# A change to a kernel

A Trainium2 kernel in raw Bass. Each change is traced through the code before it is run; then its result is given, and at the end why.

## The inputs

The reference program's inputs, by name, type and shape:

~~~text
L0_attn_x: float32 [4, 1024, 128]
L0_attn_w_qkv: float32 [384, 128]
L0_attn_b_qkv: float32 [384]
L0_attn_w_lepe: float32 [128, 1, 3]
L0_attn_b_lepe: float32 [128]
L0_ffn_g_shared: float32 [128]
L0_ffn_W1_s: float32 [2, 128, 512]
L0_ffn_b1_s: float32 [2, 512]
L0_ffn_W2_s: float32 [2, 512, 128]
L0_ffn_b2_s: float32 [2, 128]
L0_ffn_g_routed: float32 [128]
L0_ffn_W1_r: float32 [8, 128, 512]
L0_ffn_b1_r: float32 [8, 512]
L0_ffn_W2_r: float32 [8, 512, 128]
L0_ffn_b2_r: float32 [8, 128]
L0_ffn_centroids: float32 [128, 8]
~~~

## The kernel

This version passes the check below. Parts that the changes do not touch are left out, as marked.

~~~python
import concourse.bass as bass
from concourse import mybir
from contextlib import ExitStack
P = 128
C = 128
B, T = 4, 1024
NTOK = B * T
TILES = NTOK // P
BT = T // P
H, D = 16, 8
HG, J = 4, 4
GF = J * D
HID = 512
HT = HID // P
ES, ER = 2, 8
E = ES + ER
CH = 512
NCH = NTOK // CH
CT = CH // P
SCALE = float(D) ** -0.5
# ... lines 21 to 26 left out
AX = mybir.AxisListType
def wait_apart(eng, sem, value, passed):
    eng.wait_ge(sem, value)
    eng.sem_inc(passed, 1)
class Chain:
    def __init__(self, eng, sem, base=0, passed=None):
        self.eng, self.sem, self.base, self.n, self.passed = eng, sem, base, 0, passed
    def did(self, ins):
        ins.then_inc(self.sem, 1)
        self.n += 1
        return ins
    def settle(self, apart=False):
        self.eng.wait_ge(self.sem, self.base + self.n)
        if apart:
            self.eng.sem_inc(self.passed, 1)
def prologue(nc, keep, ffn, io, psum):
    QT = BT
    STEPS = 4
    with ExitStack() as ctx:
        def sb(name, shape, dt=F32):
            return ctx.enter_context(nc.sbuf_tensor(name, shape, dt))
        def sem(name):
            return ctx.enter_context(nc.semaphore(name))
# ... lines 50 to 82 left out
        passed = sem("p_passed")
# ... lines 84 to 90 left out
        own = sem("p_own")
# ... lines 92 to 101 left out
        xnT_out = sem("p_xnT_out")
        xrT_full = sem("p_xrT_full")
        xrT_out = sem("p_xrT_out")
# ... lines 105 to 114 left out
        def _(sp):
            x_v = io["x"].rearrange("b (t p) c -> b p t c", p=P)
            for i in range(2):
                sp.dma_start(x_q[i][:, :, :], x_v[i, :, :, :]).then_inc(x_in[i], 16)
                if i == 0:
                    sp.dma_start(ident[:, :], io["ident"]).then_inc(const_in, 16)
                    sp.dma_start(gains[:, :], io["gains"]).then_inc(const_in, 16)
                    sp.dma_start(cent[:, :], io["cent"]).then_inc(const_in, 16)
                    sp.dma_start(rank[:, :, :], io["rank"]).then_inc(const_in, 16)
            sp.dma_start(w1_in[0][:, :], io["w1"][:, 0, :]).then_inc(w1_ld[0], 16)
            sp.dma_start(w1_in[1][:, :], io["w1"][:, 1, :]).then_inc(w1_ld[1], 16)
            for i in range(2):
                sp.wait_ge(xn_ok, QT * (i + 1))
                sp.dma_start(x_q[i][:, :, :], x_v[2 + i, :, :, :]).then_inc(x_in[i], 16)
            with sp.Fori(1, E // 2) as pair:
                for i in range(2):
                    wait_apart(sp, w1_used, pair * 2 + i - 1, passed)
                    sp.dma_start(w1_in[i][:, :], io["w1"][:, bass.ds(pair * 2 + i, 1), :]
                                 .rearrange("p a n -> p (a n)")).then_inc(w1_ld[i], 16)
            sp.wait_ge(gateT_ok, 1)
            for h in range(2):
                sp.dma_start(io["gate_scratch"][h * P:(h + 1) * P, :], gateT[:, h, :]).then_inc(gateT_st, 16)
            sp.wait_ge(gateT_st, 32)
        @block.gpsimd
        def _(pool):
            for i in range(2):
                pool.dma_start(w2_in[i][:, :], io["w2"][:, i, :]).then_inc(w2_ld[i], 16)
            def split_pair(pair, more):
                for i in range(2):
# ... lines 144 to 146 left out
                    wait_apart(pool, w2_ld[i], 16 * (pair + 1), passed)
# ... lines 148 to 150 left out
                    if more:
                        wait_apart(pool, w2_used, e + 1, passed)
                        pool.dma_start(w2_in[i][:, :], io["w2"][:, bass.ds(e + 2, 1), :]
                                       .rearrange("p a n -> p (a n)")).then_inc(w2_ld[i], 16)
            with pool.Fori(0, E // 2 - 1) as pair:
                split_pair(pair, True)
# ... lines 157 to 162 stand in the diff
                    own_steps = Chain(dve, own, b * STEPS, passed)
                    dve.wait_ge(x_in[i], 16 * (pair + 1))
                    for t in range(QT):
                        last = nc.vector.bn_stats(st[:, t, :], x_q[i][:, t, :])
                    own_steps.did(last)
                    own_steps.settle(apart=True)
                    for t in range(QT):
                        last = nc.vector.bn_aggr(mv[:, t, :], st[:, t, :])
                    own_steps.did(last)
# ... lines 172 to 190 left out
                    for h in range(2):
# ... lines 192 to 195 left out
                        nc.vector.tensor_tensor(ffn["xrl"][:, cols], tr_r[h][:, :],
                                                ffn["xrh"][:, cols].bitcast(F32), ALU.subtract).then_inc(xrT_out, 1)
# ... lines 198 to 219 left out
            for k in range(2):
                src = score if k == 0 else left
                r.did(nc.vector.reduce_max(best[:, :], src[:, :, :], axis=AX.X))
                r.settle()
                r.did(nc.vector.tensor_tensor(hit[:, :, :], src[:, :, :], wide(best[:, :]), ALU.is_ge))
# ... lines 225 to 227 left out
                r.did(nc.vector.reduce_max(best[:, :], hit[:, :, :], axis=AX.X))
# ... lines 229 to 239 left out
            nc.vector.tensor_tensor(gate[:, :, :], gate[:, :, :], wide(rtotal[:, :]), ALU.mult).then_inc(gate_ok, 1)
            dve.wait_ge(gateT_full, 2)
# ... lines 242 to 247 stand in the diff
                    act.wait_ge(var_ok, b + 1)
                    nc.scalar.activation(sd[:, :], var_eps[:, :], ACT.Sqrt).then_inc(sd_ok, 1)
# ... lines 250 to 255 left out
                    for h in range(2):
                        act.wait_ge(xnT_full, 2 * b + h + 1 + 4)
                        nc.scalar.activation(xnT[:, bass.ds(b * T + h * CH, CH)], tr_n[h][:, :],
                                             ACT.Copy).then_inc(xnT_out, 1)
            act.wait_ge(logit_ok, 1)
            nc.scalar.activation(th[:, :, :], logit[:, 0:TILES * ER].rearrange("p (t e) -> p t e", e=ER),
                                 ACT.Tanh, scale=0.5).then_inc(th_ok, 1)
        @block.tensor
        def _(pe):
            pe.wait_ge(const_in, 64)
            pe.sem_inc(xnT_full, 4)
            with pe.Fori(0, B // 2) as pair:
                for i in range(2):
# ... lines 269 to 287 stand in the diff
            last.then_inc(logit_ok, 1)
            pe.wait_ge(gate_ok, 1)
# ... lines 290 to 293 left out
def experts(nc, keep, ffn, io, psum):
    NQ = E * HT
    NY = 1 + ER
    LAG = 3
    HB = 4
    TAIL_AT, CONV_AT = 10, 22
    with ExitStack() as ctx:
        def sb(name, shape, dt=F32):
            return ctx.enter_context(nc.sbuf_tensor(name, shape, dt))
        def sem(name):
            return ctx.enter_context(nc.semaphore(name))
# ... lines 305 to 326 left out
        passed = sem("f_passed")
# ... lines 328 to 337 left out
        pool_own = sem("f_pool_own")
        tail_ok = sem("f_tail_ok")
        aux_full = sem("f_aux_full")
# ... lines 341 to 343 left out
        rest_st = sem("f_rest_st")
# ... lines 345 to 347 left out
        conv_ok = sem("f_conv_ok")
# ... lines 349 to 359 left out
        def _(sp):
            for dst, src in ((b1, "b1"), (b2, "b2"), (wv, "wv"), (cols, "cols")):
                sp.dma_start(dst[:, :], io[src]).then_inc(const_in, 16)
            gate_v = io["gate_scratch"].rearrange("(c t e) n -> c e t n", t=CT, e=ER)
            x_v = io["x"].rearrange("b (h t p) c -> (b h) p t c", p=P, t=CT)
            rest_v = io["rest_scratch"].rearrange("(c t p) n -> c p t n", p=P, t=CT)
            def load_x(c):
                sp.dma_start(x_c[:, :, :], x_v[bass.ds(c, 1), :, :, :].rearrange("a p t c -> p (a t) c"))\
                  .then_inc(x_c_in, 16)
            def store_rest(c):
                wait_apart(sp, rest_ok, c + 1, passed)
                sp.dma_start(rest_v[bass.ds(c, 1), :, :, :].rearrange("a p t c -> p (a t) c"), rest[:, :, :])\
                  .then_inc(rest_st, 16)
            def body(c, par, tail):
                for y in range(1, NY):
                    wait_apart(sp, y_out, c * NY + (y if y <= 2 else y + 1), passed)
                    src = gate_v[bass.ds(c, 1), y - 1, :, :]
                    sp.dma_start(gates[gate_slot(y)][:, :].rearrange("p (t n) -> p t n", n=P),
                                 src.broadcast_to([P, CT, P])).then_inc(gates_in[gate_slot(y)], 16)
# ... lines 379 to 391 stand in the diff
                toks = bass.ds(c * CH, CH)
                m = slice(ht * P, (ht + 1) * P)
                bank = hid_ps[q % HB]
                pe.wait_ge(gelu_ok, c * NQ + q + 1)
                nc.tensor.matmul(bank[:, :], ffn["w1h"][:, e, m], ffn["xrh"][:, toks], start=True, stop=False)
                nc.tensor.matmul(bank[:, :], ffn["w1h"][:, e, m], ffn["xrl"][:, toks], start=False, stop=False)
                nc.tensor.matmul(bank[:, :], ffn["w1l"][:, e, m], ffn["xrh"][:, toks], start=False, stop=True)\
                  .then_inc(hid_full, 1)
            def down(c, par, q):
                e, ht = q // HT, q % HT
                y = max(0, e - ES + 1)
                first, last = q in (0, *range(ES * HT, NQ, HT)), ht == HT - 1 and e >= ES - 1
                bank = y_ps[(par + y) % 2]
                m = slice(ht * P, (ht + 1) * P)
# ... lines 406 to 412 left out
            def tail_transposes(c):
                pe.wait_ge(tail_ok, c + 1)
                pe.wait_ge(v_ok, 2 * (c // 2) + 2)
                for bank, src in ((aux[0], silu_g), (aux[1], lepe_g)):
                    for t in range(CT):
                        last = nc.tensor.transpose(bank[:, t * P:(t + 1) * P], src[:, t * P:(t + 1) * P], ident[:, :])
                    last.then_inc(aux_full, 1)
            def v_product(b, after):
                pe.wait_ge(silu_out, after)
                pe.wait_ge(rest_ok, after)
# ... lines 423 to 436 left out
            tail_transposes(NCH - 1)
        @block.scalar
        def _(act):
            act.sem_inc(gelu_ok, HB)
            act.wait_ge(const_in, 64)
            def tanh_part(c, par):
# ... lines 443 to 449 stand in the diff
                for q in range(NQ):
                    act.wait_ge(hid_full, c * NQ + q + 1)
# ... lines 452 to 456 left out
                    if q == TAIL_AT + 1 and tail:
                        silu_part(c - 1)
# ... lines 459 to 465 stand in the diff
            tanh_part(NCH - 1, 1)
            silu_part(NCH - 1)
        @block.vector
# ... lines 469 to 474 stand in the diff
            nc.vector.tensor_tensor(b2s[:, :], b2[:, 0:1], b2[:, 1:2], ALU.add).then_inc(ready, 1)
            dve.wait_ge(ready, 2)
# ... lines 477 to 483 left out
            def output(c, par, y):
                dve.wait_ge(down_ok, c * NQ + (ES + y) * HT + HB)
                bank = y_ps[(par + y) % 2]
                if y == 0:
                    nc.vector.scalar_tensor_tensor(acc[par][:, :], bank[:, :], b2s[:, 0:1],
                                                   xnT[:, bass.ds(c * CH, CH)], ALU.add, ALU.add)\
# ... lines 490 to 493 left out
                if y > 2 or not (type(c) is int and c == 0):
                    dve.wait_ge(acc_ok, c * ER + y - 2)
# ... lines 496 to 504 stand in the diff
                dve.wait_ge(v_ok, 2 * b + 2)
                dve.wait_ge(tail_ok, tails)
# ... lines 507 to 512 left out
                nc.vector.scalar_tensor_tensor(lepe[:, :], v_pad[:, 2:T + 2], cols[:, 2:3], lepe[:, :],
                                               ALU.mult, ALU.add).then_inc(conv_ok, 1)
# ... lines 515 to 526 left out
            rest_part(NCH - 1)
        @block.gpsimd
        def _(pool):
# ... lines 530 to 534 left out
            def tail_part(c, par):
                wait_apart(pool, tanh_ok, c + 1, passed)
# ... lines 537 to 547 stand in the diff
                if tail:
# ... lines 549 to 552 left out
            tail_part(NCH - 1, 1)
def attention(nc, keep, io, psum):
    N = B * HG
    KT = T // P
# ... lines 557 to 570 stand in the diff
        def sem(name):
            return ctx.enter_context(nc.semaphore(name))
# ... lines 573 to 576 left out
        cosine = sb("cosine", [P, KT, D // 2])
        sine = sb("sine", [P, KT, D // 2])
        pre = sb("pre", [P, KT, W])
        expd = sb("expd", [P, KT, 2 * GF])
        feat = sb("feat", [P, KT, 2 * J, D])
        rope = [sb(f"rope{i}", [P, KT, 2 * J, D // 2]) for i in range(4)]
        turned = sb("turned", [P, KT, 2 * J, D])
        stage = [sb(f"stage{i}", [P, KT, 2 * J, ROWS], F32R) for i in range(2)]
        v_raw = [sb(f"v_raw{i}", [P, KT, J, D]) for i in range(2)]
        v_st = [sb(f"v_st{i}", [P, KT, J, ROWS]) for i in range(2)]
        k_raw = [sb(f"k_raw{i}", [P, T], F32R) for i in range(2)]
        q_raw = [sb(f"q_raw{i}", [P, T], F32R) for i in range(2)]
# ... lines 589 to 603 stand in the diff
        passed = sem("a_passed")
# ... lines 605 to 610 left out
        pool_own = sem("a_pool_own")
        front_ok = sem("a_front_ok")
        raw_ok = sem("a_raw_ok")
        qmask_in = [sem(f"a_qmask_in{i}") for i in range(2)]
# ... lines 615 to 620 stand in the diff
        s_full = sem("a_s_full")
        exp_ok = sem("a_exp_ok")
        pv_ok = sem("a_pv_ok")
        pv_out = sem("a_pv_out")
        rsum_ok = sem("a_rsum_ok")
        attn_ok = sem("a_attn_ok")
        res_ok = sem("a_res_ok")
# ... lines 628 to 630 left out
        block = ctx.enter_context(nc.Block())
        def items(eng, body):
            for n in (-2, -1, 0):
                body(n, n % 2)
# ... lines 635 to 652 stand in the diff
            if f:
                out += [(AT_QKV[h], "qkv", h) for h in range(2)]
            if a:
                out += [(AT_SHIFT1, "shift", 1)]
            if a:
                out += [(SLOTS // 2 + 5, "out", 0)]
            if m:
# ... lines 660 to 667 stand in the diff
        @block.sync
        def _(sp):
            for dst, src in ((w_all, "wqkv"), (bias, "bqkv"), (cosine, "cosine"), (sine, "sine")):
                sp.dma_start(dst[:, :, :], io[src]).then_inc(const_in, 16)
            rest_v = io["rest_scratch"].rearrange("(b t p) (g f) -> p b g t f", p=P, t=KT, f=GF)
            out_v = io["out"].rearrange("b (h t p) (g f) -> p b g h t f", p=P, t=CT, f=GF)
            def body(n, par):
# ... lines 675 to 681 stand in the diff
                if m:
                    wait_apart(sp, raw_ok, 4 * (n + 2), passed)
                    if a:
                        sp.wait_ge(s_full, SLOTS * n)
# ... lines 686 to 705 stand in the diff
            items(sp, body)
            for h in range(2):
# ... lines 708 to 713 stand in the diff
            pool.wait_ge(const_in, 64)
            def front(f, par, base):
                own = Chain(pool, pool_own, base, passed)
                if not (type(f) is int and f < 2):
                    wait_apart(pool, pre_ok, 2 * (f - 1), passed)
                nc.gpsimd.tensor_copy(x_cur[par][:, :], xnT[:, bass.ds((f // HG) * T, T)]).then_inc(cur_ok, 1)
                nc.gpsimd.tensor_copy(w_cur[par][:, :], w_all[:, bass.ds(f % HG, 1), :]
                                      .rearrange("p a n -> p (a n)")).then_inc(cur_ok, 1)
                pool.wait_ge(exp_f_ok, f + 1)
                wait_apart(pool, pre_ok, 2 * (f + 1), passed)
                qk = pre[:, :, 0:2 * GF]
                flat = feat[:, :, :, :].rearrange("p t j d -> p t (j d)")
                own.did(nc.gpsimd.tensor_scalar(flat, qk, 0.0, None, ALU.max))
                own.did(nc.gpsimd.tensor_scalar(expd[:, :, :], expd[:, :, :], 1.0, None, ALU.min))
                nc.gpsimd.tensor_copy(v_raw[par][:, :, :, :].rearrange("p t j d -> p t (j d)"),
                                      pre[:, :, 2 * GF:W]).then_inc(front_ok, 1)
                own.settle()
                own.did(nc.gpsimd.tensor_tensor(flat, flat, expd[:, :, :], ALU.add))
                own.settle()
                cos_w = cosine[:, :, :].rearrange("p t (a d) -> p t a d", a=1).broadcast_to([P, KT, 2 * J, D // 2])
                sin_w = sine[:, :, :].rearrange("p t (a d) -> p t a d", a=1).broadcast_to([P, KT, 2 * J, D // 2])
                even, odd = feat[:, :, :, 0:D:2], feat[:, :, :, 1:D:2]
                for dst, src, table in ((0, even, cos_w), (1, odd, sin_w), (2, even, sin_w), (3, odd, cos_w)):
                    own.did(nc.gpsimd.tensor_tensor(rope[dst][:, :, :, :], src, table, ALU.mult))
                own.settle()
                own.did(nc.gpsimd.tensor_tensor(turned[:, :, :, 0:D:2], rope[0][:, :, :, :], rope[1][:, :, :, :],
                                                ALU.subtract))
                own.did(nc.gpsimd.tensor_tensor(turned[:, :, :, 1:D:2], rope[2][:, :, :, :], rope[3][:, :, :, :],
                                                ALU.add))
                own.settle(apart=True)
                if not (type(f) is int and f < 2):
                    wait_apart(pool, q_sh_ok, 2 * (f - 1), passed)
                st = stage[par]
                own.did(nc.gpsimd.tensor_copy(st[:, :, :, HI0:D].rearrange("p t j d -> p (t j) d"),
                                              turned[:, :, :, :].rearrange("p t j d -> p (t j) d")))
                own.did(nc.gpsimd.tensor_copy(st[:, :, 0:J, THIRD:THIRD + D], turned[:, :, 0:J, :]))
                own.did(nc.gpsimd.tensor_copy(st[:, :, J:2 * J, SECOND:SECOND + D], turned[:, :, J:2 * J, :]))
                own.settle()
                nc.gpsimd.tensor_tensor(st[:, :, 0:J, SECOND:SECOND + D], turned[:, :, 0:J, :],
                                        st[:, :, 0:J, HI0:D].bitcast(F32), ALU.subtract).then_inc(front_ok, 1)
                nc.gpsimd.tensor_tensor(st[:, :, J:2 * J, THIRD:THIRD + D], turned[:, :, J:2 * J, :],
                                        st[:, :, J:2 * J, HI0:D].bitcast(F32), ALU.subtract).then_inc(front_ok, 1)
# ... lines 756 to 764 stand in the diff
                own.did(nc.gpsimd.tensor_tensor(stage[par][:, ts, 0:J, SHIFT + 1:SHIFT + 2], src,
                                                hi.bitcast(F32), ALU.subtract))
                own.settle()
                pool.sem_inc(shift_ok, 1)
                assert own.n == POOL_MAX
            def values(m, par):
                if not (type(m) is int and m < 2):
                    pool.wait_ge(pv_ok, GROUPS * (m - 1) + 2)
                wait_apart(pool, front_ok, 3 * m + 1, passed)
                nc.gpsimd.tensor_copy(v_st[par][:, :, :, 0:D].rearrange("p t j d -> p (t j) d"),
                                      v_raw[par][:, :, :, :].rearrange("p t j d -> p (t j) d")).then_inc(v_st_ok, 1)
            def combine(n, par, h, base):
                own = Chain(pool, pool_own, base, passed)
                pool.wait_ge(attn_ok, 2 * n + h + 1)
                pool.wait_ge(rest_in[par], 16 * (n // 2 + 1))
                if not (type(n) is int and n == 0):
                    pool.wait_ge(res_st[h], 16 * n)
                a_v = attn[h][:, :, :, :].rearrange("p t j d -> p t (j d)")
                gate = silu_t[:, bass.ds((n // HG) * KT + h * CT, CT), bass.ds((n % HG) * GF, GF)]
                own.did(nc.gpsimd.tensor_tensor(result[h][:, :, :], a_v, gate, ALU.mult))
# ... lines 785 to 798 stand in the diff
                if f:
                    front(n + 2, par, base)
                    base = base + POOL_FRONT
                if m:
                    values(n + 1, 1 - par)
                if a:
                    combine(n, par, 0, base)
                    base = base + POOL_OUT
# ... lines 807 to 814 stand in the diff
            pe.wait_ge(ready, 5)
            pe.sem_inc(pv_ok, 2)
            def score(n, par, s):
                qh, kt, j = s // (KT * J), s // J % KT, s % J
                if s == 0:
                    pe.wait_ge(kmask_in[par], 16 * J * (n // 2 + 1))
# ... lines 821 to 827 stand in the diff
                if g == 0:
# ... lines 829 to 850 stand in the diff
                        pe.wait_ge(cur_ok, 2 * (n + 3))
                    if kind in "kq":
                        pe.wait_ge(front_ok, 3 * (n + 3))
# ... lines 854 to 860 stand in the diff
                        if kind == "qkv":
                            last = nc.tensor.matmul(bank[:, t * W:(t + 1) * W], x_cur[par][:, tile * P:(tile + 1) * P],
                                                    w_cur[par][:, :], start=True, stop=True)
                            continue
                        if kind == "out":
                            src = pv_sb[:, t * P:(t + 1) * P]
                        else:
                            st = stage[par if kind != "shift" or part == 1 else 1 - par]
                            heads = slice(J, 2 * J) if kind == "k" else slice(0, J)
                            src = st[:, tile, heads, :].rearrange("p j r -> p (j r)").bitcast(F32)
                        last = nc.tensor.transpose(bank[:, t * P:(t + 1) * P], src, ident[:, :])
# ... lines 872 to 897 stand in the diff
                    if kind == "qkv" and part == 1:
                        act.wait_ge(pre_ok, 2 * (n + 3))
                        nc.scalar.activation(expd[:, :, :], pre[:, :, 0:2 * GF], ACT.Exp).then_inc(exp_f_ok, 1)
                    if kind in ("k", "q", "shift"):
                        act.wait_ge(round_full, r + 1)
# ... lines 903 to 909 stand in the diff
                        nc.scalar.activation(dst[:, part * CH:(part + 1) * CH], bank[:, :], ACT.Copy)\
                          .then_inc(q_sh_ok if kind == "shift" else raw_ok, 1)
                        done = (2 * (n + (part == 0)) + part + 1) if kind == "shift" \
                            else 4 * (n + 2) + 2 * (kind == "q") + part + 1
                        act.wait_ge(q_sh_ok if kind == "shift" else raw_ok, done)
# ... lines 915 to 928 stand in the diff
                nc.vector.memset(stage[i][:, :, :, SHIFT:ROWS].bitcast(F32), 0.0).then_inc(ready, 1)
            nc.vector.memset(q_mask[0][:, :, :].bitcast(F32), 0.0)
            for i in range(2):
                nc.vector.memset(k_mask[i][:, :, :].bitcast(F32), 0.0)
            dve.wait_ge(ready, 3)
            for i in range(2):
# ... lines 935 to 945 stand in the diff
                        dve.wait_ge(round_full, r + 1)
                        f = n + 2
                        if part == 0 and not (type(n) is int and n < -1):
                            dve.wait_ge(front_ok, 3 * f)
                        wide = bias[:, bass.ds(f % HG, 1), :].broadcast_to([P, CT, W])
                        nc.vector.tensor_tensor(pre[:, part * CT:(part + 1) * CT, :],
                                                bank[:, 0:CT * W].rearrange("p (t w) -> p t w", w=W),
                                                wide, ALU.add).then_inc(pre_ok, 1)
                        dve.wait_ge(pre_ok, 2 * f + part + 1)
                        dve.sem_inc(round_free, 1)
                    if kind == "out":
# ... lines 957 to 980 stand in the diff
    with ExitStack() as ctx:
        keep = {
            "ident": ctx.enter_context(nc.sbuf_tensor("ident", [P, P], F32)),
            "xnT": ctx.enter_context(nc.sbuf_tensor("xnT", [P, NTOK], F32)),
            "silu_t": ctx.enter_context(nc.sbuf_tensor("silu_t", [P, TILES, C], F32)),
# ... lines 986 to 988 left out
        with ExitStack() as c2:
            psum = [c2.enter_context(nc.psum_tensor(f"ps{i}", [P, 512], F32)) for i in range(8)]
            ffn = {k: c2.enter_context(nc.sbuf_tensor(k, [P, NTOK], F32R)) for k in ("xrh", "xrl")}
            ffn |= {k: c2.enter_context(nc.sbuf_tensor(k, [P, E, HID], F32R)) for k in ("w1h", "w1l", "w2h", "w2l")}
# ... lines 993 to 1001 stand in the diff
    import concourse.bacc as bacc
# ... lines 1003 to 1042 left out
~~~

## The check

Each version is built for the chip and then run in the instruction-level simulator with its race detector on. The run must end, and the outputs must be finite and agree with the reference within bounds. A version can fail by a data race, a semaphore race, a deadlock, NaN or inf, wrong values, a read of memory that it has not written, or a refusal by the build. The simulator fills memory that was never written with NaN and refuses most reads of bytes that still belong to an earlier tile. The race detector takes semaphore waits and drains, with what follows from them, as order. Queue order serves between TensorE's matmuls and transposes, except in the row-tile case below; on another engine it does not order a compute instruction's write after an earlier compute instruction's read, whatever the distance. It also counts as data races, when nothing orders them, two engines on one PSUM bank and 32-partition quadrant, reads included; two matmuls from different row tiles of one tiling mode into one bank and quadrant; and two Pool instructions in which different Q7 cores both read or both write the same 16 partitions, the cores being counted from each operand's start partition. A wait on an engine's compute instruction covers its earlier compute instructions. Most reads of SBUF or PSUM bytes last written under another tensor's name are refused, padding included.

## Change 1, to the kernel above

~~~diff
--- before.py
+++ after.py
@@ -157,6 +157,7 @@
             split_pair(E // 2 - 1, False)
         @block.vector
         def _(dve):
+            dve.sem_inc(xrT_out, 2)
             with dve.Fori(0, B // 2) as pair:
                 for i in range(2):
                     b = pair * 2 + i
@@ -242,6 +243,7 @@
             nc.vector.tensor_copy(gateT[:, :, :].rearrange("p h n -> p (h n)"), tr_g[:, 0:2 * P]).then_inc(gateT_ok, 1)
         @block.scalar
         def _(act):
+            act.sem_inc(xnT_out, 2)
             with act.Fori(0, B // 2) as pair:
                 for i in range(2):
                     b = pair * 2 + i
@@ -269,19 +271,19 @@
                     b = pair * 2 + i
                     for h in range(2):
                         pe.wait_ge(xn_ok, QT * b + 4 * (h + 1))
-                        pe.wait_ge(xnT_out, 2 * b)
+                        pe.wait_ge(xnT_out, 2 * b + 2)
                         for k in range(4):
                             last = nc.tensor.transpose(tr_n[h][:, k * P:(k + 1) * P], xn_q[i][:, 4 * h + k, :],
                                                        ident[:, :])
                         last.then_inc(xnT_full, 1)
                     for h in range(2):
                         pe.wait_ge(xr_ok, QT * b + 4 * (h + 1))
-                        pe.wait_ge(xrT_out, 2 * b)
+                        pe.wait_ge(xrT_out, 2 * b + 2)
                         for k in range(4):
                             last = nc.tensor.transpose(tr_r[h][:, k * P:(k + 1) * P], xr_q[i][:, 4 * h + k, :],
                                                        ident[:, :])
                         last.then_inc(xrT_full, 1)
-            pe.wait_ge(xnT_out, 2 * B)
+            pe.wait_ge(xnT_out, 2 * B + 2)
             for t in range(TILES):
                 last = nc.tensor.matmul(logit[:, t * ER:(t + 1) * ER], xnT[:, t * P:(t + 1) * P], cent[:, :],
                                         start=True, stop=True)
@@ -379,13 +381,15 @@
                     if y == 4 and tail:
                         store_rest(c - 1)
                         load_x(c)
+            sp.sem_inc(rest_st, 16)
             load_x(0)
             chunks(sp, body)
             store_rest(NCH - 1)
-            sp.wait_ge(rest_st, 16 * NCH)
+            sp.wait_ge(rest_st, 16 * (NCH + 1))
         @block.tensor
         def _(pe):
             pe.sem_inc(down_ok, HB)
+            pe.sem_inc(aux_full, 2)
             pe.wait_ge(const_in, 64)
             def up(c, q):
                 e, ht = q // HT, q % HT
@@ -443,7 +447,7 @@
                 act.wait_ge(acc_ok, (c + 1) * ER)
                 nc.scalar.activation(tanh_g[:, :], acc[par][:, :], ACT.Tanh, scale=0.5).then_inc(tanh_ok, 1)
             def silu_part(c):
-                act.wait_ge(aux_full, 2 * c + 1)
+                act.wait_ge(aux_full, 2 * c + 1 + 2)
                 nc.scalar.activation(silu_t[:, bass.ds(c * CT, CT), :],
                                      aux[0][:, :].rearrange("p (t n) -> p t n", n=P), ACT.Copy).then_inc(silu_out, 1)
             def body(c, par, tail):
@@ -459,7 +463,7 @@
                     if q == CONV_AT + 1 and par == 0:
                         for h in range(2):
                             act.wait_ge(v_full, c + h + 1)
-                            act.wait_ge(conv_ok, c // 2)
+                            act.wait_ge(conv_ok, c // 2 + 1)
                             nc.scalar.activation(v_pad[:, 1 + h * CH:1 + (h + 1) * CH], aux[h][:, :],
                                                  ACT.Identity, bias=cols[:, 4:5]).then_inc(v_ok, 1)
             chunks(act, body)
@@ -469,6 +473,7 @@
         def _(dve):
             dve.sem_inc(split_ok, 2)
             dve.sem_inc(y_out, 2)
+            dve.sem_inc(conv_ok, 1)
             nc.vector.memset(v_pad[:, 0:1], 0.0)
             nc.vector.memset(v_pad[:, T + 1:T + 2], 0.0).then_inc(ready, 1)
             dve.wait_ge(const_in, 64)
@@ -496,9 +501,9 @@
                 nc.vector.scalar_tensor_tensor(gated[slot][:, :], bank[:, :], b2[:, ES + y - 1:ES + y],
                                                gates[slot][:, :], ALU.add, ALU.mult).then_inc(y_out, 1)
             def rest_part(c):
-                dve.wait_ge(aux_full, 2 * c + 2)
+                dve.wait_ge(aux_full, 2 * c + 2 + 2)
                 dve.wait_ge(x_c_in, 16 * (c + 1))
-                dve.wait_ge(rest_st, 16 * c)
+                dve.wait_ge(rest_st, 16 * (c + 1))
                 nc.vector.tensor_tensor(rest[:, :, :], aux[1][:, :].rearrange("p (t n) -> p t n", n=P),
                                         x_c[:, :, :], ALU.add).then_inc(rest_ok, 1)
             def convolve(b, tails):
@@ -537,11 +542,10 @@
                 own = Chain(pool, pool_own, 2 * c)
                 own.did(nc.gpsimd.tensor_scalar(tanh_g[:, :], tanh_g[:, :], 0.5, 0.5, ALU.mult, ALU.add))
                 own.settle()
-                if not (type(c) is int and c == 0):
-                    pool.wait_ge(aux_full, 2 * c)
+                pool.wait_ge(aux_full, 2 * c + 2)
                 own.did(nc.gpsimd.tensor_tensor(silu_g[:, :], acc[par][:, :], tanh_g[:, :], ALU.mult))
                 own.settle()
-                pool.wait_ge(conv_ok, c // 2 + 1)
+                pool.wait_ge(conv_ok, c // 2 + 2)
                 nc.gpsimd.tensor_tensor(lepe_g[:, :], lepe[:, par * CH:(par + 1) * CH], silu_g[:, :],
                                         ALU.mult).then_inc(tail_ok, 1)
             def body(c, par, tail):
@@ -557,14 +561,15 @@
     QH = T // CH
     SLOTS = QH * KT * J
     GROUPS = QH * KT
-    PAIRS = KT * J
+    HALVES = 2 * KT * J
+    SB, MB = 4, 2
     W = 3 * GF
     ROWS = 32
     HI0, SECOND, THIRD, SHIFT = 0, D, 2 * D, 3 * D
     FRONT_ROUNDS, ROUNDS = 6, 10
     POOL_FRONT, POOL_MAX, POOL_OUT = 12, 2, 1
     POOL_STEPS = POOL_FRONT + QH * POOL_MAX + QH * POOL_OUT
-    AT_SHIFT1, AT_QKV, AT_K, AT_Q, AT_SHIFT0 = 12, (2, 5), (44, 47), (50, 53), 40
+    AT_SHIFT1, AT_QKV, AT_K, AT_Q, AT_SHIFT0, AT_LAST_OUT = 14, (3, 9), (44, 47), (50, 53), 40, 6
     with ExitStack() as ctx:
         def sb(name, shape, dt=F32):
             return ctx.enter_context(nc.sbuf_tensor(name, shape, dt))
@@ -589,15 +594,16 @@
         k_mask = [sb(f"k_mask{i}", [P, J, T], F32R) for i in range(2)]
         q_mask = [sb(f"q_mask{i}", [P, J, T], F32R) for i in range(2)]
         q_sh = [sb(f"q_sh{i}", [P, T], F32R) for i in range(2)]
-        neg_max = [sb(f"neg_max{i}", [P, KT, J, 1]) for i in range(2)]
+        neg_half = [sb(f"neg_half{i}", [P, KT, J, 2]) for i in range(2)]
+        neg_max = sb("neg_max", [P, KT, J, 1])
         prob = [sb(f"prob{i}", [P, J, CH]) for i in range(2)]
         pv_sb = sb("pv_sb", [P, CH])
         r_sum = sb("r_sum", [P, CT, J, 1])
         attn = [sb(f"attn{i}", [P, CT, J, D]) for i in range(2)]
         rest = [sb(f"rest_a{i}", [P, KT, GF]) for i in range(2)]
         result = [sb(f"result{i}", [P, CT, GF]) for i in range(2)]
-        s_ps = [psum[0], psum[1]]
-        m_ps = [psum["m0"], psum["m1"]]
+        s_ps = psum[0:SB]
+        m_ps = psum[SB:SB + MB]
         pv_ps = psum[6]
         bank = psum[7]
         const_in = sem("a_const_in")
@@ -615,6 +621,7 @@
         kmask_in = [sem(f"a_kmask_in{i}") for i in range(2)]
         max_full = sem("a_max_full")
         max_ok = sem("a_max_ok")
+        neg_ok = sem("a_neg_ok")
         shift_ok = sem("a_shift_ok")
         q_sh_ok = sem("a_q_sh_ok")
         v_st_ok = sem("a_v_st_ok")
@@ -635,18 +642,20 @@
             with eng.Fori(0, (N - 4) // 2) as pair:
                 body(pair * 2 + 1, 1)
                 body(pair * 2 + 2, 0)
-            for n in range(N - 3, N):
+            for n in range(N - 3, N + 1):
                 body(n, n % 2)
         def has(n):
             if type(n) is not int:
                 return True, True, True
-            return n >= 0, 0 <= n + 1 < N, n + 2 < N
+            return 0 <= n < N, 0 <= n + 1 < N, n + 2 < N
+        def after(n):
+            return type(n) is not int or 1 <= n <= N
         def rounds_before(n):
-            if type(n) is not int or 0 <= n <= N - 2:
-                return 2 * FRONT_ROUNDS + 1 + ROUNDS * n
-            if n < 0:
-                return FRONT_ROUNDS * (n + 2)
-            return rounds_before(N - 2) + ROUNDS - FRONT_ROUNDS
+            if type(n) is int and n < 1:
+                return sum(len(schedule(i)) for i in range(-2, n))
+            if type(n) is not int or n <= N - 2:
+                return rounds_before(0) + ROUNDS * n - 1
+            return rounds_before(n - 1) + len(schedule(n - 1))
         def schedule(n):
             a, m, f = has(n)
             out = []
@@ -660,8 +669,8 @@
                 out += [(AT_SHIFT0, "shift", 0)]
             if f:
                 out += [(AT_K[h], "k", h) for h in range(2)] + [(AT_Q[h], "q", h) for h in range(2)]
-            if a:
-                out += [(SLOTS, "out", 1)]
+            if after(n):
+                out += [(AT_LAST_OUT, "out", 1)]
             return [(*r, i) for i, r in enumerate(sorted(out, key=lambda r: r[0]))]
         def at(n, slot):
             return [(kind, part, rounds_before(n) + i) for s, kind, part, i in schedule(n) if s == slot]
@@ -675,7 +684,7 @@
                 a, m, f = has(n)
                 if a:
                     if not (type(n) is int and n < 2):
-                        wait_apart(sp, res_ok, 2 * (n - 1), passed)
+                        wait_apart(sp, res_ok, 2 * (n - 1) + 2, passed)
                     src = rest_v[:, bass.ds(n // HG, 1), bass.ds(n % HG, 1), :, :]
                     sp.dma_start(rest[par][:, :, :], src.rearrange("p b g t f -> p (b g t) f"))\
                       .then_inc(rest_in[par], 16)
@@ -686,20 +695,20 @@
                     for j in range(J):
                         sp.dma_start(k_mask[1 - par][j * ROWS:(j + 1) * ROWS, j, :].bitcast(F32),
                                      k_raw[1 - par][j * ROWS:(j + 1) * ROWS, :].bitcast(F32)).then_inc(kmask_in[1 - par], 16)
+                if after(n):
+                    store(n - 1, 1)
                 if a:
                     store(n, 0)
                 if f:
                     wait_apart(sp, raw_ok, 4 * (n + 3), passed)
                     if a:
-                        sp.wait_ge(max_full, PAIRS * (n + 1))
+                        sp.wait_ge(max_full, HALVES * (n + 1))
                     for j in range(J):
                         rows = slice(j * ROWS, j * ROWS + SHIFT)
                         sp.dma_start(q_mask[par][rows, j, :].bitcast(F32),
                                      q_raw[par][rows, :].bitcast(F32)).then_inc(qmask_in[par], 16)
-                if a:
-                    store(n, 1)
             def store(n, h):
-                wait_apart(sp, res_ok, 2 * n + h + 1, passed)
+                wait_apart(sp, res_ok, 2 * n + h + 1 + 2, passed)
                 dst = out_v[:, bass.ds(n // HG, 1), bass.ds(n % HG, 1), h, :, :]
                 sp.dma_start(dst.rearrange("p b g t f -> p (b g t) f"), result[h][:, :, :]).then_inc(res_st[h], 16)
             sp.wait_ge(ready, 5)
@@ -708,6 +717,7 @@
                 sp.wait_ge(res_st[h], 16 * N)
         @block.gpsimd
         def _(pool):
+            pool.sem_inc(res_ok, 2)
             for i in range(2):
                 nc.gpsimd.memset(v_st[i][:, :, :, D:ROWS], 0.0)
             nc.gpsimd.memset(q_mask[1][:, :, :].bitcast(F32), 0.0).then_inc(ready, 1)
@@ -756,9 +766,9 @@
                 assert own.n == POOL_FRONT
             def shift(m, par, h, base):
                 own = Chain(pool, pool_own, base, passed)
-                wait_apart(pool, max_ok, PAIRS * m + (h + 1) * PAIRS // 2 + 2, passed)
+                wait_apart(pool, neg_ok, 2 * m + h + 1, passed)
                 ts = slice(h * CT, (h + 1) * CT)
-                src = neg_max[par][:, ts, :, :]
+                src = neg_max[:, ts, :, :]
                 hi = stage[par][:, ts, 0:J, SHIFT:SHIFT + 1]
                 own.did(nc.gpsimd.tensor_copy(hi, src))
                 own.settle()
@@ -785,14 +795,21 @@
                 own.settle()
                 nc.gpsimd.tensor_tensor(result[h][:, :, :], result[h][:, :, :],
                                         rest[par][:, h * CT:(h + 1) * CT, :], ALU.add).then_inc(res_ok, 1)
+            def steps_of(n):
+                a, m, f = has(n)
+                return POOL_OUT * (after(n) + a) + POOL_MAX * (a + m) + POOL_FRONT * f
+            def steps_before(n):
+                if type(n) is int and n < 1:
+                    return sum(steps_of(i) for i in range(-2, n))
+                if type(n) is not int or n <= N - 2:
+                    return steps_before(0) + POOL_STEPS * n - POOL_OUT
+                return steps_before(n - 1) + steps_of(n - 1)
             def body(n, par):
                 a, m, f = has(n)
-                if type(n) is not int or 0 <= n <= N - 2:
-                    base = 2 * POOL_FRONT + POOL_MAX + POOL_STEPS * n
-                elif n < 0:
-                    base = POOL_FRONT * (n + 2)
-                else:
-                    base = 2 * POOL_FRONT + POOL_MAX + POOL_STEPS * (N - 2) + POOL_STEPS - POOL_FRONT
+                base = steps_before(n)
+                if after(n):
+                    combine(n - 1, 1 - par, 1, base)
+                    base = base + POOL_OUT
                 if a:
                     shift(n, par, 1, base)
                     base = base + POOL_MAX
@@ -807,8 +824,6 @@
                 if m:
                     shift(n + 1, 1 - par, 0, base)
                     base = base + POOL_MAX
-                if a:
-                    combine(n, par, 1, base)
             items(pool, body)
         @block.tensor
         def _(pe):
@@ -821,7 +836,7 @@
                 if s in (0, SLOTS // 2):
                     pe.wait_ge(q_sh_ok, 2 * n + qh + 1)
                 pe.wait_ge(exp_ok, SLOTS * n + s + 1)
-                nc.tensor.matmul(s_ps[s % 2][:, :], k_mask[par][:, j, kt * P:(kt + 1) * P],
+                nc.tensor.matmul(s_ps[s % SB][:, :], k_mask[par][:, j, kt * P:(kt + 1) * P],
                                  q_sh[par][:, qh * CH:(qh + 1) * CH], start=True, stop=True).then_inc(s_full, 1)
             def weigh(n, par, g):
                 kt = g % KT
@@ -829,22 +844,19 @@
                     pe.wait_ge(v_st_ok, n + 1)
                 if kt == 0:
                     pe.wait_ge(pv_out, QH * n + g // KT + 1)
-                pe.wait_ge(exp_ok, SLOTS * n + J * (g + 1) + 2)
+                pe.wait_ge(exp_ok, SLOTS * n + J * (g + 1) + SB)
                 for j in range(J):
                     last = nc.tensor.matmul(pv_ps[j * ROWS:(j + 1) * ROWS, :], v_st[par][:, kt, j, :],
                                             prob[g % 2][:, j, :], start=kt == 0, stop=kt == KT - 1)
                 last.then_inc(pv_ok, 1)
             def maxima(m, par, k):
-                qt, j = k // J, k % J
+                qt, j, kh = k // 2 // J, k // 2 % J, k % 2
                 if k == 0:
                     pe.wait_ge(qmask_in[par], 16 * J * (m // 2 + 1))
                     pe.wait_ge(raw_ok, 4 * (m + 1))
-                pe.wait_ge(max_ok, PAIRS * m + k + 1)
-                for kh in range(2):
-                    last = nc.tensor.matmul(m_ps[k % 2][:, kh * CH:(kh + 1) * CH],
-                                            q_mask[par][:, j, qt * P:(qt + 1) * P],
-                                            k_raw[par][:, kh * CH:(kh + 1) * CH], start=True, stop=True)
-                last.then_inc(max_full, 1)
+                pe.wait_ge(max_ok, HALVES * m + k + 1)
+                nc.tensor.matmul(m_ps[k % MB][:, :], q_mask[par][:, j, qt * P:(qt + 1) * P],
+                                 k_raw[par][:, kh * CH:(kh + 1) * CH], start=True, stop=True).then_inc(max_full, 1)
             def rounds(n, par, slot):
                 for kind, part, r in at(n, slot):
                     if kind == "qkv":
@@ -854,7 +866,7 @@
                     if kind == "shift":
                         pe.wait_ge(shift_ok, 2 * (n + (part == 0)) + part + 1)
                     if kind == "out":
-                        pe.wait_ge(pv_out, QH * n + part + 1 + 1)
+                        pe.wait_ge(pv_out, QH * (n - part) + part + 1 + 1)
                     pe.wait_ge(round_free, r + 1)
                     for t in range(CT):
                         tile = part * CT + t
@@ -872,26 +884,26 @@
                     last.then_inc(round_full, 1)
             def body(n, par):
                 a, m, f = has(n)
-                for s in range(SLOTS + 1):
-                    if a and s < SLOTS:
+                for s in range(SLOTS):
+                    if a:
                         score(n, par, s)
-                    if m and s % 2 == 1:
-                        maxima(n + 1, 1 - par, s // 2)
+                    if m:
+                        maxima(n + 1, 1 - par, s)
                     if a and s % J == 1 and s > J:
                         weigh(n, par, s // J - 1)
-                    if a and s == SLOTS:
-                        weigh(n, par, GROUPS - 1)
+                    if s == 1 and after(n):
+                        weigh(n - 1, 1 - par, GROUPS - 1)
                     rounds(n, par, s)
             items(pe, body)
         @block.scalar
         def _(act):
-            act.sem_inc(exp_ok, 2)
+            act.sem_inc(exp_ok, SB)
             def soften(n, par, s):
                 qh, kt, j = s // (KT * J), s // J % KT, s % J
                 if j == 0:
                     act.wait_ge(pv_ok, GROUPS * n + s // J + 1)
                 act.wait_ge(s_full, SLOTS * n + s + 1)
-                nc.scalar.activation(prob[s // J % 2][:, j, :], s_ps[s % 2][:, :], ACT.Exp, scale=SCALE)\
+                nc.scalar.activation(prob[s // J % 2][:, j, :], s_ps[s % SB][:, :], ACT.Exp, scale=SCALE)\
                   .then_inc(exp_ok, 1)
             def rounds(n, par, slot):
                 for kind, part, r in at(n, slot):
@@ -903,7 +915,7 @@
                         other = kind == "shift" and part == 0
                         dst = {"k": k_raw, "q": q_raw, "shift": q_sh}[kind][1 - par if other else par]
                         if kind == "k" and has(n)[0]:
-                            act.wait_ge(max_full, PAIRS * (n + 1))
+                            act.wait_ge(max_full, HALVES * (n + 1))
                             act.wait_ge(kmask_in[par], 16 * J * (n // 2 + 1))
                         if kind == "q" and has(n)[0]:
                             act.wait_ge(qmask_in[par], 16 * J * (n // 2 + 1))
@@ -915,14 +927,14 @@
                         act.sem_inc(round_free, 1)
             def body(n, par):
                 a, m, f = has(n)
-                for s in range(SLOTS + 1):
-                    if a and s < SLOTS:
+                for s in range(SLOTS):
+                    if a:
                         soften(n, par, s)
                     rounds(n, par, s)
             items(act, body)
         @block.vector
         def _(dve):
-            dve.sem_inc(max_ok, 2)
+            dve.sem_inc(max_ok, MB)
             dve.sem_inc(round_free, 1)
             dve.sem_inc(pv_out, 1)
             for i in range(2):
@@ -935,11 +947,19 @@
                 nc.vector.memset(stage[i][:, :, J:2 * J, SHIFT:SHIFT + 2].bitcast(F32), 1.0)
                 nc.vector.memset(v_st[i][:, :, :, D:D + 1], 1.0).then_inc(ready, 1)
             def largest(m, par, k):
-                qt, j = k // J, k % J
-                dve.wait_ge(max_full, PAIRS * m + k + 1)
-                nc.vector.tensor_reduce(out=neg_max[par][:, qt, j, :], in_=m_ps[k % 2][:, :], axis=AX.X, op=ALU.max,
-                                        negate=True)\
+                qt, j, kh = k // 2 // J, k // 2 % J, k % 2
+                dve.wait_ge(max_full, HALVES * m + k + 1)
+                nc.vector.tensor_reduce(out=neg_half[par][:, qt, j, kh:kh + 1], in_=m_ps[k % MB][:, :], axis=AX.X,
+                                        op=ALU.max, negate=True)\
                    .then_inc(max_ok, 1)
+                if (k + 1) % (HALVES // 2) == 0:
+                    h = k // (HALVES // 2)
+                    ts = slice(h * CT, (h + 1) * CT)
+                    dve.wait_ge(max_ok, HALVES * m + k + 1 + MB)
+                    if not (type(m) is int and m == 0):
+                        dve.wait_ge(shift_ok, 2 * (m - 1) + h + 1)
+                    nc.vector.tensor_tensor(neg_max[:, ts, :, :], neg_half[par][:, ts, :, 0:1],
+                                            neg_half[par][:, ts, :, 1:2], ALU.min).then_inc(neg_ok, 1)
             def rounds(n, par, slot):
                 for kind, part, r in at(n, slot):
                     if kind == "qkv":
@@ -957,24 +977,26 @@
                         dve.wait_ge(round_full, r + 1)
                         v = bank[:, :].rearrange("p (t j r) -> p t j r", t=CT, r=ROWS)
                         nc.vector.reciprocal(r_sum[:, :, :, :], v[:, :, :, D:D + 1]).then_inc(rsum_ok, 1)
-                        dve.wait_ge(rsum_ok, 2 * n + part + 1)
-                        if not (type(n) is int and n == 0):
-                            dve.wait_ge(res_ok, 2 * n)
+                        item = n - part
+                        dve.wait_ge(rsum_ok, 2 * item + part + 1)
+                        dve.wait_ge(res_ok, 2 * (item - 1) + part + 1 + 2)
                         nc.vector.tensor_tensor(attn[part][:, :, :, :], v[:, :, :, 0:D],
                                                 r_sum[:, :, :, :].broadcast_to([P, CT, J, D]),
                                                 ALU.mult).then_inc(attn_ok, 1)
-                        dve.wait_ge(attn_ok, 2 * n + part + 1)
+                        dve.wait_ge(attn_ok, 2 * item + part + 1)
                         dve.sem_inc(round_free, 1)
             def take_values(n, h):
                 dve.wait_ge(pv_ok, GROUPS * n + (h + 1) * KT + 2)
                 nc.vector.tensor_copy(pv_sb[:, :], pv_ps[:, :]).then_inc(pv_out, 1)
             def body(n, par):
                 a, m, f = has(n)
-                for s in range(SLOTS + 1):
-                    if m and s % 2 == 1:
-                        largest(n + 1, 1 - par, s // 2)
-                    if a and s in (SLOTS // 2 + 2, SLOTS):
-                        take_values(n, s // SLOTS)
+                for s in range(SLOTS):
+                    if m:
+                        largest(n + 1, 1 - par, s)
+                    if a and s == SLOTS // 2 + 2:
+                        take_values(n, 0)
+                    if s == 2 and after(n):
+                        take_values(n - 1, 1)
                     rounds(n, par, s)
             items(dve, body)
 def build(nc, io):
@@ -993,9 +1015,7 @@
             prologue(nc, keep, ffn, io, psum)
             experts(nc, keep, ffn, io, psum)
         with ExitStack() as c3:
-            def bank(name, n=1):
-                return c3.enter_context(nc.psum_tensor(name, [P, 512 * n], F32))
-            psum = {0: bank("s0"), 1: bank("s1"), "m0": bank("m0", 2), "m1": bank("m1", 2), 6: bank("pv"), 7: bank("sh")}
+            psum = [c3.enter_context(nc.psum_tensor(f"pa{i}", [P, 512], F32)) for i in range(8)]
             attention(nc, keep, io, psum)
 def kernel(**inputs):
     import numpy as np
~~~

### Trace

1. Hunks, in order.
 - DVE primes `xrT_out` by 2 and ACT primes `xnT_out` by 2. PE waits on both move up by 2.
 - SP primes `rest_st` by 16. The final wait and `rest_part` follow.
 - PE primes `aux_full` by 2 and DVE primes `conv_ok` by 1. The waits in `silu_part`, `rest_part`, `tail_part` and the v_pad copy shift.
 - Constants: `PAIRS` becomes `HALVES`, `SB, MB = 4, 2`, `AT_QKV` becomes (3, 9), `AT_SHIFT1` 14, `AT_LAST_OUT` 6.
 - SBUF: `neg_half[2]` and a single `neg_max`. PSUM: `s_ps` four banks, `m_ps` two. New semaphore `neg_ok`.
 - `items` runs to n = N; `has`, `after`, `rounds_before` and `schedule` are rewritten, so "out" 1 of item n-1 runs in body n at slot 6.
 - SP: `res_ok` waits +2, and `store(n - 1, 1)` moves into body n.
 - Pool: primes `res_ok`, `shift` waits `neg_ok`, `steps_before` is new, and `combine(n - 1, 1 - par, 1)` comes first in body n.
 - PE: score bank `s % SB`, one maxima matmul per slot, last `weigh` at s == 1 of the next body.
 - ACT and DVE follow: primes, loops of SLOTS, `largest` by halves, shifted out rounds.
 - `build` allocates eight one-bank PSUM tensors.

2. Prologue. `xnT_out` starts at 2 by ACT's own `sem_inc`. At b = 0 the wait is 2; at b = 3 it is 8, and three pairs of copies plus 2 give 8. The last wait, 2*4+2 = 10, equals 8 copies plus 2. `xrT_out` counts alike, on DVE. The prime and the copies come from one engine each. This closes.

3. Experts. `rest_st`: `rest_part(0)` needs 16, given by the prime; `rest_part(c)` needs 16(c+1), met by the prime plus c stores. The first store waits for `rest_ok`, which follows `rest_part(0)`'s wait, so the prime and a DMA are not in flight over one threshold. `aux_full`: `tail_part(c)` needs 2c+2, meaning c transposes pairs plus 2; `silu_part(c)` needs 2c+3, `rest_part(c)` 2c+4. `conv_ok`: ACT needs c//2+1 (prime plus c//2 convolutions), Pool c//2+2. All agree with the old counts plus the prime. The left-out lines of `convolve` are not judged.

4. Banks in attention. `s_ps` uses 0..3, `m_ps` 4 and 5, `pv_ps` 6, `bank` 7. Score s waits `exp_ok` ≥ 64n+s+1 with 4 primed, so soften s-4 has finished on that bank. Maxima k waits `max_ok` ≥ 64m+k+1 with 2 primed, so reduction k-2 has finished. Each score or maxima output is 512 fp32, one bank, which is the most that the Trainium skill's PSUM page allows. Does `weigh` wait long enough? 64n+4(g+1)+4 means 4(g+1) softens of the item. Closed.

5. `neg_max`. `largest` at k = 31 and 63 waits `max_ok` for 64m+k+1+2, covering its own last reduction, then writes a half of `neg_max`. From m = 1 it first waits `shift_ok` 2(m-1)+h+1, which Pool adds after `own.settle()` over both readers. Pool reads after `neg_ok` 2m+h+1. A minimum of two negated maxima is the negated maximum. The `neg_half` slot is rewritten at m+2, after the `shift_ok` waits of m+1 that follow `neg_ok` of m. Closed.

6. Counts. Rounds: n = -2 has 6, n = -1 has 7, n = 0 has 9 (no "out" 1). So `rounds_before(1)` = 22, and 13+10-1 = 22. Pool steps: 12, 14, 17 give 43 before n = 1, and 26+18-1 = 43. These agree.

7. `res_ok`. After `combine(i, h)` it is 2+2i+h+1. DVE's out round waits 2(item-1)+part+3, exactly the combine of the same half one item earlier; for item 0 that is 1 or 2, met by the prime. SP's reload of `rest[par]` at n waits 2n, which is reached by `combine(n-2, 1)`. Stores wait 2n+h+3. Closed.

8. Order across engines in body n = 1, the first with `after(n)` (Fori pair = 0). Is the Pool work that PE needs at slot 3 ahead of Pool work that needs PE's slot 6?
 - Pool's body: `combine(n - 1, 1 - par, 1, base)`, then `shift(n, par, 1, base)`, then `front(n + 2, par, base)`.
 - That combine is item 0, half 1: `pool.wait_ge(attn_ok, 2 * n + h + 1)` gives `attn_ok` ≥ 2.
 - `attn_ok` is raised only by DVE's "out" rounds, one each. Body 0 holds "out" 0 at slot 37, so the value after body 0 is 1. The second comes from `(AT_LAST_OUT, "out", 1)`, slot 6 of body 1.
 - On DVE that round waits `round_full`, raised by PE's transposes of the same round at PE slot 6.
 - PE reaches slot 3 first, by `AT_QKV` = (3, 9): `pe.wait_ge(cur_ok, 2 * (n + 3))`, which is `cur_ok` ≥ 8.
 - `cur_ok` rises by two per `front`: f = 0 in body -2, f = 1 in body -1, f = 2 in body 0. That makes 6. The next two are the copies to `x_cur` and `w_cur` at the start of `front(3)`, in Pool's body 1, behind the combine.
 
 So PE at slot 3 waits for Pool's `front(3)`. Pool is held in `combine(0, ·, 1)` by `attn_ok` ≥ 2. DVE cannot supply it without PE's round at slot 6, which is behind slot 3 on PE.

9. Can anything break the ring? An initial credit on `cur_ok` or `attn_ok` would. The Pool start adds only `res_ok` 2; PE adds only `pv_ok` 2; ACT adds `exp_ok`; DVE adds `max_ok`, `round_free` and `pv_out`; the lines left out of attention lie among its declarations. Could the out round precede the qkv round? `sorted(out, key=lambda r: r[0])` puts 3 before 6, and `rounds(n, par, slot)` follows the slot loop. Could Pool overtake its own wait? The wait stands in Pool's queue ahead of `front`, and that queue is strict FIFO in the Trainium skill's account of engine queues. None helps.

10. Was it the move that made the ring? Formerly "out" 1 sat at slot 64 of its own body and its combine ended Pool's body n, so by PE's slot 2 of the next body its round had already been issued. With both carried over, the combine needs a round that follows the qkv round. The finding depends on no timing: any schedule holds PE at slot 3 of body 1.

11. Remaining places. PE's last `weigh(n-1, 15)` at s = 1 and DVE's `take_values(n-1, 1)` at s = 2 come before slot 3 and finish. Soften at s = 4 waits `pv_ok` 16n+2, which that weigh gives. SP's `store(n-1, 1)` also waits for the same stalled combine, so SP joins the stall but does not cause it.

12. Weighing. Steps 2 to 7 found counts and memory order consistent, with no race met earlier among the printed lines. Step 8 is certain: PE, Pool and DVE wait on each other in attention's body n = 1. The forecast is a deadlock.

Verdict before the run: it deadlocks (chance of passing: 3 in 100).

### Result

The version deadlocked.

~~~text
DeadlockException: Deadlock detected!
simulate(): machine quiescent with 6 timeline(s) still parked — deadlock:
  Core 0: PL waits for DVE, DVE waits for PE, PE waits for PL.
  The program has branches, so an instruction said to be still to come may never run.
  Core 0: PL is stuck at I-16073 (FusedRegOps): a_attn_ok (Sem182) is 1 and must be >= 2. DVE I-10449 (TensorTensor, kernel.py:983) would add 1, but comes 15 instructions after I-16459, where DVE is stuck; 10 more instructions would add to it.
  Core 0: DVE is stuck at I-16459 (FusedRegOps, just before kernel.py:971): a_round_full (Sem160) is 22 and must be >= 23. PE I-6330 (Matmult, kernel.py:874) would add 1, but comes 4 instructions after I-16111, where PE is stuck; 37 more instructions would add to it.
  Core 0: PE is stuck at I-16111 (FusedRegOps, just before kernel.py:874): a_cur_ok (Sem159) is 6 and must be >= 8. PL I-5248 (TensorCopy, kernel.py:729) would add 1, but comes 17 instructions after I-16073, where PL is stuck; 5 more instructions would add to it.
  Core 0: ACT is stuck at I-8828 (Activation, kernel.py:906): a_s_full (Sem177) is 68 and must be >= 69. PE I-6263 (Matmult, kernel.py:839) adds 1 on each pass of its loop, and PE is stuck in that loop at I-16111; 319 more instructions would add to it.
  Core 0: SP is stuck at I-4911 (EventSemaphore, just before kernel.py:713): a_res_ok (Sem183) is 3 and must be >= 4. PL I-5226 (TensorTensor, kernel.py:796) would add 1, but comes 6 instructions after I-16073, where PL is stuck; 10 more instructions would add to it.
~~~

## Trying a fix

Step 8 found it: the `AT_LAST_OUT` round follows the first qkv round. PL's `a_attn_ok` 1 of 2, DVE's `a_round_full` 22 of 23 and PE's `a_cur_ok` 6 of 8 are its ring. A repair must place that round after `take_values` and before slot 3; slot 2 does.

~~~diff
--- before.py
+++ after.py
@@ -570,5 +570,5 @@
     POOL_FRONT, POOL_MAX, POOL_OUT = 12, 2, 1
     POOL_STEPS = POOL_FRONT + QH * POOL_MAX + QH * POOL_OUT
-    AT_SHIFT1, AT_QKV, AT_K, AT_Q, AT_SHIFT0, AT_LAST_OUT = 14, (3, 9), (44, 47), (50, 53), 40, 6
+    AT_SHIFT1, AT_QKV, AT_K, AT_Q, AT_SHIFT0, AT_LAST_OUT = 14, (3, 9), (44, 47), (50, 53), 40, 2
     with ExitStack() as ctx:
         def sb(name, shape, dt=F32):
~~~

At slot 2 PE has issued the last `weigh` and that slot's maxima, and DVE runs `take_values` before its rounds, so the out round needs nothing from Pool's body n. Its `res_ok` threshold belongs to body n-1. Then the combine can end and `front` can raise `cur_ok`. Round and step totals stay as they were, and PE, ACT and DVE read one schedule. The remaining risk is a race or stall further on that the ring hid. Chance of passing: 88 in 100.

The patched version passed the check.

The run confirms that moving "out" 1 to slot 2 opens the ring; the patched version was not run on a chip. It cures the fault and keeps "out" 1 carried over, giving up four slots of its delay.

"A repair must place that round after `take_values` and before slot 3" is too narrow. By the code, `AT_QKV` could start after slot 6, or the `cur_ok` copies could precede the combine.

## Why change 1 failed

The deciding rule is the code's instruction order: a wait holds back everything behind it in its engine's queue. The Trainium skill's PSUM page calls the GpSimd and VectorE queues strict FIFO and has matmuls run in program order, so a chip would hang too.

Before the change, "out" 1 at `SLOTS` of its own body preceded the next body's qkv rounds, so the combine could end before `front` was due.

The trace in hindsight. The forecast was right, by the real cause, and step 8 decided it. The message finds DVE one round earlier than the round that step 8 names: `a_round_full` 23 is the wait of the qkv round at slot 3, which PE has not issued, and the "out" 1 round behind it would need 24. Step 6's 22 rounds before body 1 and step 11's stalled `store(n-1, 1)` also hold.

Step 9 is false in "The Pool start adds only `res_ok` 2": Pool's start also adds 1 to `ready` with the `q_mask[1]` memset. Neither credit touches the ring.

Step 3 left `convolve`'s left-out lines unjudged, and step 9 assumed that attention's left-out lines are only declarations. The stall in attention's body 1 could not test the later trips of steps 4, 5 and 7. The patched version ran them to the end without a reported race, with "out" 1 at slot 2.

To carry over. When a stage is carried over into the next loop body, list each engine's waits of that body in issue order and check that no carried-over wait stands ahead of work that another engine needs before it can issue the round that satisfies the wait.
